# A change to a kernel

A Trainium2 kernel in raw Bass. Each change is traced through the code before it is run; then its result is given, and at the end why.

## The inputs

From the reference program:

~~~python
kernel_name = 'mk_xattn_ffn_d1_seqx_r4_1a9166'
~~~

The reference program's inputs, by name, type and shape:

~~~text
x: float32 [16, 100, 256]
ctx_768: float32 [16, 361, 192]
L0_xattn_Wq: float32 [256, 1024]
L0_xattn_Wkv: float32 [192, 2048]
L0_xattn_Wproj: float32 [1024, 256]
L0_xattn_bproj: float32 [256]
L0_ffn_router_w: float32 [7, 256]
L0_ffn_routing_bias: float32 [7]
L0_ffn_sw1: float32 [704, 256]
L0_ffn_sw2: float32 [256, 704]
L0_ffn_sw3: float32 [704, 256]
L0_ffn_ew1: float32 [7, 704, 256]
L0_ffn_ew2: float32 [7, 256, 704]
L0_ffn_ew3: float32 [7, 704, 256]
~~~

## The kernel

This version passes the check below. Parts that the changes do not touch are left out, as marked.

~~~python
from contextlib import ExitStack
import numpy as np
import concourse.bass as bass
from concourse import mybir
F32 = mybir.dt.float32
F32R = mybir.dt.float32r
U32 = mybir.dt.uint32
I32 = mybir.dt.int32
ACT = mybir.ActivationFunctionType
ALU = mybir.AluOpType
AX = mybir.AxisListType
B, LQ, C = 16, 100, 256
LKV, CTX = 361, 192
H, DK = 16, 64
HD = H * DK
PAIRS = H // 2
STEPS = B * PAIRS
PER = 2 * PAIRS
CC = C // 128
LKE = LKV + 1
KT = 121
NKT = 3
LKP = KT * NKT
LKA = LKP + 1
SCALE = float(DK) ** -0.5
# ... lines 26 to 32 stand in the diff
IR = I - IM
T = 128
NT = (B * LQ + E * (T - 1)) // T
W13 = 2 * I
WROW = CC * W13 + IC * C
XW = C + 2
CHB = 4
CHN = CHB * LQ
CHUNKS = B // CHB
NC_ = (B * LQ + T - 1) // T
SATURATED = 16.64
# ... lines 44 to 46 left out
def const_slice(cst, name):
    at = 0
    for k, n in PARTS.items():
        if k == name:
            return cst[:, at:at + n]
        at += n
def constants():
    q = np.arange(LQ)
    e = np.arange(E)
    row = dict(desc=E - e, jt=T * np.arange(NC_), before=T * (e[None, :] < e[:, None]).reshape(-1),
               upto=(e[None, :] <= e[:, None]).reshape(-1), tidx=np.arange(NT))
# ... lines 58 to 60 left out
def build(nc, x, ylay, wq, wkv, wproj, bproj, eye, router, rbias, experts, consts, out):
    xs_dram = nc.dram_tensor("xs_dram", (NT * T, XW), F32, kind="Internal").ap()
    with ExitStack() as ctx:
        def sb(name, shape, dt=F32):
            return ctx.enter_context(nc.sbuf_tensor(name, shape, dt))
        def sem(name):
            return ctx.enter_context(nc.semaphore(name))
        ident = sb("ident", [128, 128])
        x_sb = sb("x_sb", [LQ, B, C])
        bp_sb = sb("bp_sb", [LQ, C])
        xnT = sb("xnT", [128, CC, B * LQ])
        w_sh = sb("w_sh", [128, WROW])
        expo = sb("expo", [LQ, B])
        stats = sb("stats", [LQ, B, 6])
        mv = sb("mv", [LQ, B, 2])
        rstd = sb("rstd", [LQ, B])
# ... lines 77 to 82 stand in the diff
        wq_sb = sb("wq_sb", [128, CC, HD])
        wp_sb = sb("wp_sb", [128, PAIRS, C])
        w_raw = w_sh[:, 0:4 * HD].rearrange("p (v a n) -> p v a n", v=2, a=2)
        w_hi = sb("w_hi", [128, 2, 2, HD], F32R)
        w_lo = sb("w_lo", [128, 2, 2, HD], F32R)
# ... lines 88 to 94 left out
        v_sb = sb("v_sb", [KT, 2, NKT, HD])
        probs = sb("probs", [LQ, 2, 2, LKA])
        nmax = sb("nmax", [LQ, 2, 2])
        rsum = sb("rsum", [LQ, 2, 2])
        rinv = sb("rinv", [LQ, 2, 2])
# ... lines 100 to 112 stand in the diff
        cmp = sb("cmp", [LQ, E, max(NC_, E, NT)])
        tmp = sb("tmp", [LQ, B, E])
        small = sb("small", [LQ, 12, B])
        ntile = sb("ntile", [LQ, 4, E])
        pos = sb("pos", [LQ, B], U32)
        tile_ex = sb("tile_ex", [1, NT], I32)
        tile_exf = sb("tile_exf", [1, NT])
        xr = sb("xr", [LQ, B, XW])
# ... lines 121 to 132 left out
        ps = ctx.enter_context(nc.psum_tensor("ps", [128, 8, 512], F32))
        ps_s, ps_t = ps[:, 0:2, :], ps[:, 2:4, :]
        ps_o, ps_y, ps_kq, ps_v = (ps[:, i, :] for i in range(4, 8))
        QO = 384
        ld_id, ld_bp, ld_wq, ld_wp = (sem(f"ld_{n}") for n in ("id", "bp", "wq", "wp"))
        ld_x = [sem(f"ld_x{i}") for i in range(4)]
        ld_wkv = [sem("ld_wk"), sem("ld_wv")]
        w_rounded = sem("w_rounded")
        y_loaded = [sem("y_loaded0"), sem("y_loaded1")]
        pads_ready, w_split, y_split = sem("pads_ready"), sem("w_split"), sem("y_split")
        bias_added = sem("bias_added")
        y_step = sem("y_step")
        stat_ready, aggr_ready, rstd_ready, xn_ready = sem("stat_ready"), sem("aggr_ready"), sem("rstd_ready"), sem("xn_ready")
        xt_ready, xnT_ready = sem("xt_ready"), sem("xnT_ready")
        scores_ready, nmax_ready, exp_done, rinv_ready, p_ready = (sem(n) for n in (
            "scores_ready", "nmax_ready", "exp_done", "rinv_ready", "p_ready"))
        pT_in_psum, pT_ready, pv_ready, o_ready, proj_ready, x1_ready = (sem(n) for n in (
            "pT_in_psum", "pT_ready", "pv_ready", "o_ready", "proj_ready", "x1_ready"))
        kq_in_psum, kq_hi_ready, kq_lo_ready, v_in_psum, v_ready = (sem(n) for n in (
            "kq_in_psum", "kq_hi_ready", "kq_lo_ready", "v_in_psum", "v_ready"))
        ld_router, ld_wsh, ld_wex, zero_ready, zero_done = (sem(n) for n in ("ld_router", "ld_wsh", "ld_wex", "zero_ready", "zero_done"))
        stats1, logits_in_psum, lmax_ready, prob_ready, onehot_ready, prefix_ready, tiles_known, pos_ready = (sem(n) for n in (
# ... lines 155 to 160 stand in the diff
            "xsT_in_psum", "xsT_ready", "rgu_in_psum", "rsilu_ready", "rh_ready", "rhT_in_psum", "rhT_ready", "ry_in_psum", "ry_ready", "idx_ready"))
        def each_tile(eng, step):
            step(0, 0)
            with eng.Fori(0, (NT - 3) // 2) as i:
# ... lines 165 to 180 left out
        def static(it):
            return isinstance(it, int)
        def steps_left(it, u, lag=0):
            return not static(it) or 0 <= it * PER + u - lag < STEPS
        @block.sync
        def _(sp):
            sp.dma_start(w_raw[:, 1], wkv[:, 1]).then_inc(ld_wkv[1], 16)
            sp.dma_start(w_raw[:, 0], wkv[:, 0]).then_inc(ld_wkv[0], 16)
            sp.dma_start(ident[:], eye).then_inc(ld_id, 16)
            sp.dma_start(wq_sb[:], wq.rearrange("(k p) n -> p k n", p=128)).then_inc(ld_wq, 16)
            for i in range(1, 4):
                sp.dma_start(x_sb[:, 4 * i:4 * i + 4, :], x.rearrange("b q c -> q b c")[:, 4 * i:4 * i + 4, :]).then_inc(ld_x[i], 16)
            sp.dma_start(y_raw[:, 1], ylay[:, 1]).then_inc(y_loaded[1], 16)
            sp.dma_start(bp_sb[:], bproj.partition_broadcast(LQ)).then_inc(ld_bp, 16)
            sp.dma_start(wp_sb[:], wproj.rearrange("(g p) n -> p g n", p=128)).then_inc(ld_wp, 16)
            sp.dma_start(router_sb[:], router.rearrange("(k p) e -> p k e", p=128)).then_inc(ld_router, 16)
            sp.dma_start(rb_sb[:], rbias.partition_broadcast(LQ)).then_inc(ld_router, 16)
            sp.dma_start(cst[:], consts).then_inc(ld_router, 16)
            sp.wait_ge(w_split, 2)
            sp.dma_start(w_sh[:], experts[0]).then_inc(ld_wsh, 16)
            sp.wait_ge(zero_ready, 1)
            sp.dma_start(xs_dram.rearrange("(t p) c -> p t c", p=T), zeros[:].unsqueeze(1).broadcast_to([T, NT, XW])).then_inc(zero_done, 16)
            def load_y(b, par):
                sp.wait_ge(y_split, b - 1)
                sp.dma_start(y_raw[:, par], ylay[:, bass.ds(b, 1)].rearrange("p a k l -> p (a k) l")).then_inc(y_loaded[par], 16)
            with sp.Fori(1, B // 2) as it:
                for par in range(2):
                    load_y(2 * it + par, par)
            sp.wait_ge(x1_ready, B)
            for e in range(E):
                sp.dma_start(w_ex[:, e, :], experts[e + 1]).then_inc(ld_wex, 16)
            def store_base(c):
                sp.wait_ge(xacc_ready, c * CHB + CHB)
# ... lines 214 to 224 left out
        def _(pool):
# ... lines 226 to 229 left out
            def split_y(b, par):
                pool.wait_ge(y_loaded[par], 8 * (b - par) + 16)
                pool.tensor_tensor(ya_hi[:, par, :], y_raw[:, par, 0, :], one[:].broadcast_to([128, LKA]), ALU.mult)
                pool.tensor_tensor(yb_hl[:, par, :], y_raw[:, par, 1, :], one[:].broadcast_to([128, LKA]), ALU.mult).then_inc(y_step, 1)
                pool.wait_ge(y_step, 2 * b + 1)
                pool.tensor_tensor(ya_lo[:, par, :], y_raw[:, par, 0, :], ya_hi[:, par, :].bitcast(F32), ALU.subtract).then_inc(y_step, 1)
                pool.wait_ge(y_step, 2 * b + 2)
                pool.tensor_tensor(yb_hl[64:128, par, :], y_raw[64:128, par, 1, :], yb_hl[64:128, par, :].bitcast(F32), ALU.subtract).then_inc(y_split, 1)
                pool.wait_ge(y_split, b + 1)
            split_y(0, 0)
            for i, (lo, hi) in enumerate(GROUPS):
                pool.wait_ge(aggr_ready, 2 * i + 2)
# ... lines 242 to 251 stand in the diff
                    b = it * 2 + u // PAIRS
                    pool.wait_ge(kq_in_psum, PAIRS * b + PAIRS)
                    split_y(b + 2, u // PAIRS)
# ... lines 255 to 263 stand in the diff
                pool.indirect_dma_start(out=xs_dram, out_offset=bass.IndirectOffsetOnAxis(ap=pos[:, b:b + 1], axis=0),
                                        in_=xr[:, b, :], in_offset=None).then_inc(xs_written, 16)
            def add_tile(t, par):
                if tile_in(t):
                    pool.wait_ge(ry_ready, t + 1)
                    pool.wait_ge(base_stored, 16 * CHUNKS)
                    pool.indirect_dma_start(out=out.rearrange("b q c -> (b q) c"), out_offset=bass.IndirectOffsetOnAxis(ap=idx[:, par:par + 1], axis=0),
                                            in_=y_out[:, par, :], in_offset=None, bounds_check=B * LQ - 1, oob_is_err=False,
                                            compute_op=ALU.add).then_inc(y_added[par], 16)
            for t in range(NT):
                add_tile(t, t % 2)
            pool.wait_ge(y_added[0], 16 * ((NT + 1) // 2))
            pool.wait_ge(y_added[1], 16 * (NT // 2))
# ... lines 277 to 289 stand in the diff
                for i, (w, a, y) in enumerate(parts):
                    pe.matmul(acc[:, 0:LKE], w[:, 0, a, cols], y[:, par, 0:LKE], start=i == 0, stop=i == 4)
# ... lines 292 to 320 stand in the diff
                more = not static(it) or b + 1 < B
                if steps_left(it, u):
                    if static(it) and n:
                        pe.wait_ge(exp_done, n)
                    elif not static(it):
                        pe.wait_ge(exp_done, n)
                    if not more or (static(it) and it == 0 and u == 0):
                        pe.wait_ge(kq_lo_ready, n + 1)
# ... lines 329 to 344 left out
                if steps_left(it, u, 3):
# ... lines 346 to 349 left out
                    elif go == 0:
                        pe.wait_ge(x1_ready, it * 2 + (u - 3) // PAIRS)
                    last = pe.matmul(ps_y[:LQ, 0:C], oT[:, 1 - buf, :], wp_sb[:, go, :], start=go == 0, stop=go == PAIRS - 1)
                    if go == PAIRS - 1:
                        last.then_inc(proj_ready, 1)
                if steps_left(it, u, 1):
                    pe.wait_ge(p_ready, n)
                    if static(it) and n == 1:
                        pass
                    elif not steps_left(it, u, 2):
                        pe.wait_ge(pT_ready, n - 1)
                    for h in range(2):
# ... lines 362 to 389 stand in the diff
                if not isinstance(i, int) or i >= 2:
                    pe.wait_ge(h_ready, i - 1)
                bank = 2 * (m % 2)
                for side in range(1 if m == IC - 1 else 2):
                    lo = 2 * IM if m == IC - 1 else side * IM + m * 128
                    for k in range(CC):
                        last = pe.matmul(ps[:, bank + side, 0:CHN], w_sh[:, k * W13 + lo:k * W13 + lo + 128],
                                         xnT[:, k, bass.ds(c * CHN, CHN)], start=k == 0, stop=k == CC - 1)
                last.then_inc(gu_in_psum, 1)
            def shared_down(c, first):
                pe.wait_ge(h_ready, c * IC + IC)
                for j in range(CHB):
                    if not (first and j < 2):
                        pe.wait_ge(xacc_ready, c * CHB + j - 1)
                    for m in range(IC):
                        rows = 128 if m < IC - 1 else IR
                        last = pe.matmul(ps[:LQ, 4 + j % 2, 0:C], hT[:rows, m, j * LQ:(j + 1) * LQ],
# ... lines 407 to 416 stand in the diff
                for m in range(IC):
                    shared_up(c, m)
                shared_down(c, False)
            pe.wait_ge(ld_wex, 16 * E)
# ... lines 421 to 428 left out
            def routed(t, par):
# ... lines 430 to 441 left out
                if tile_in(t, 1):
# ... lines 443 to 446 left out
                    for m in range(IC):
                        rows = 128 if m < IC - 1 else IR
# ... lines 449 to 451 left out
                if tile_in(t):
                    pe.wait_ge(rh_ready, t + 1)
                    for m in range(IC):
                        cols = 128 if m < IC - 1 else IR
# ... lines 456 to 458 left out
            pe.wait_ge(tiles_known, 1)
            each_tile(pe, routed)
        @block.scalar
# ... lines 462 to 473 stand in the diff
                    act.activation(kT[0:64, 2 * g + h, :], acc[64 * h:64 * h + 64, 0:LKE], ACT.Copy)
                for h in range(2):
# ... lines 476 to 491 stand in the diff
                more = not static(it) or b + 1 < B
                if steps_left(it, u):
                    act.wait_ge(nmax_ready, n + 1)
# ... lines 495 to 497 left out
                if steps_left(it, u, 2):
                    act.wait_ge(pv_ready, n - 1)
                    for h in range(2):
                        last = act.activation(oT[64 * h:64 * h + 64, buf, :], ps_o[64 * h:64 * h + 64, h * LQ:(h + 1) * LQ], ACT.Copy)
                    last.then_inc(o_ready, 1)
                if more and 1 <= g < 1 + VU:
# ... lines 504 to 513 stand in the diff
                i = c * IC + m
                act.wait_ge(gu_in_psum, i + 1)
                if not isinstance(i, int) or i >= 1:
                    act.wait_ge(h_ready, i)
                rows = 128 if m < IC - 1 else IR
                act.activation(silu[:rows, 0:CHN], ps[:rows, 2 * (m % 2), 0:CHN], ACT.Silu).then_inc(silu_ready, 1)
# ... lines 520 to 525 left out
            def routed(t, par):
                if tile_in(t, 1):
# ... lines 528 to 530 left out
                    act.activation(hT_rt[1 - par][:IR, IC - 1, :], hT_ps[:IR, IC - 1, :], ACT.Copy).then_inc(rhT_ready, 1)
# ... lines 532 to 535 left out
                    act.activation(silu[:, 0:IM], ps_flat[:, 0:IM], ACT.Silu)
                    act.activation(silu[:, IM:I], ps_flat[:, 2 * IM:2 * IM + IR], ACT.Silu).then_inc(rsilu_ready, 1)
            each_tile(act, routed)
# ... lines 539 to 547 stand in the diff
                last.then_inc(stat_ready, 1)
            def variance(i):
                lo, hi = GROUPS[i]
                for b in range(lo, hi):
                    last = dve.bn_aggr(mv[:, b, :], stats[:, b, :])
# ... lines 553 to 569 stand in the diff
                    dve.tensor_tensor(kT[64:128, 2 * g + h, :], acc[64 * h:64 * h + 64, 0:LKE], kT[0:64, 2 * g + h, :].bitcast(F32), ALU.subtract)
                for h in range(2):
                    for half in range(2):
                        rows = slice(64 * half, 64 * half + 64)
# ... lines 574 to 596 stand in the diff
                more = not static(it) or b + 1 < B
                if steps_left(it, u):
                    dve.wait_ge(scores_ready, n + 1)
                    dve.tensor_reduce(nmax[:, buf, :], ps_s[:LQ, :, 0:LKV], AX.X, ALU.max, negate=True).then_inc(nmax_ready, 1)
                bp = it * 2 + (u - 1) // PAIRS
                if (not static(it) or bp + 1 < B) and not (static(it) and n == 0):
                    kq_lo(n + PAIRS, (u - 1) % PAIRS)
                if steps_left(it, u):
                    dve.wait_ge(exp_done, n + 1)
                    dve.reciprocal(rinv[:, buf, :], rsum[:, buf, :]).then_inc(rinv_ready, 1)
# ... lines 607 to 691 stand in the diff
                    dve.tensor_tensor(hT[:, m, :], silu[:, 0:CHN], ps[:, 2 * (m % 2) + 1, 0:CHN], ALU.mult).then_inc(h_ready, 1)
                else:
                    dve.tensor_tensor(hT[:IR, m, :], silu[:IR, 0:CHN], ps[IR:128, 2 * (m % 2), 0:CHN], ALU.mult).then_inc(h_ready, 1)
            def shared_acc(c):
                for j in range(CHB):
                    b = c * CHB + j
# ... lines 698 to 704 stand in the diff
            ps_flat = ps[:].rearrange("p k n -> p (k n)")
            def tile_in_T(t, par):
                dve.wait_ge(xsT_in_psum, t + 1)
                dve.tensor_copy(meta_in[:, par, :], xs[:, par, C:XW])
                dve.tensor_copy(xsT[:, par, :, :], ps[:, 6, 0:CC * T].rearrange("p (k q) -> p k q", k=CC)).then_inc(xsT_ready, 1)
# ... lines 710 to 732 left out
    up = np.concatenate([w1[:IM], w3[:IM], w1[IM:], w3[IM:]]).T
# ... lines 734 to 765 left out
~~~

## The check

Each version is built for the chip and then run in the instruction-level simulator with its race detector on. The run must end, and the outputs must be finite and agree with the reference within bounds. A version can fail by a data race, a semaphore race, a deadlock, NaN or inf, wrong values, a read of memory that it has not written, or a refusal by the build. The simulator fills memory that was never written with NaN and refuses most reads of bytes that still belong to an earlier tile.

## Change 1, to the kernel above

~~~diff
--- before.py
+++ after.py
@@ -26,7 +26,8 @@
 EPS = 1e-5
 VU = 2 * NKT
 GROUPS = ((0, 4), (4, B))
-LATE = {0: [1], 1: [2], 2: [3], 4: [4, 5, 6], 5: [7, 8, 9], 6: [10, 11, 12], 7: [13, 14, 15]}
+V_BANKS = (7, 0, 1)
+KQ_BANKS = (6, 4, 2, 3)
 E, I = 7, 704
 IC = 6
 IM = 640
@@ -77,6 +78,7 @@
         router_sb = sb("router_sb", [128, CC, E])
         rb_sb = sb("rb_sb", [LQ, E])
         cst = sb("cst", [LQ, CN])
+        logit = sb("logit", [LQ, B, E])
         attention = ctx.enter_context(ExitStack())
         def sb(name, shape, dt=F32):
             return attention.enter_context(nc.sbuf_tensor(name, shape, dt))
@@ -100,13 +102,13 @@
         pT = sb("pT", [KT, 2, NKT, 2, LQ])
         oT = sb("oT", [128, 2, LQ])
         xn = sb("xn", [LQ, 2, C])
+        x1T = sb("x1T", [128, CC, LQ])
         zeros = sb("zeros", [128, XW])
         one = sb("one", [128, 1])
         attention.close()
         def sb(name, shape, dt=F32):
             return ctx.enter_context(nc.sbuf_tensor(name, shape, dt))
         w_ex = sb("w_ex", [128, E, WROW])
-        logit = sb("logit", [LQ, B, E])
         key = sb("key", [LQ, B, E])
         onehot = sb("onehot", [LQ, B, E])
         cum = sb("cum", [LQ, 2, B, E])
@@ -155,6 +157,7 @@
             "stats1", "logits_in_psum", "lmax_ready", "prob_ready", "onehot_ready", "prefix_ready", "tiles_known", "pos_ready"))
         gu_in_psum, silu_ready, h_ready, down_ready, xacc_ready = (sem(n) for n in (
             "gu_in_psum", "silu_ready", "h_ready", "down_ready", "xacc_ready"))
+        x1n_ready, aggr1, var1, logit_ready = (sem(n) for n in ("x1n_ready", "aggr1", "var1", "logit_ready"))
         base_stored, xs_written, dve_chain = sem("base_stored"), sem("xs_written"), sem("dve_chain")
         xs_loaded, y_added = [sem("xs_loaded0"), sem("xs_loaded1")], [sem("y_added0"), sem("y_added1")]
         xsT_in_psum, xsT_ready, rgu_in_psum, rsilu_ready, rh_ready, rhT_in_psum, rhT_ready, ry_in_psum, ry_ready, idx_ready = (sem(n) for n in (
@@ -242,10 +245,8 @@
                 pool.tensor_tensor(rstd[:, lo:hi], rstd[:, lo:hi], expo[:, lo:hi], ALU.pow).then_inc(rstd_ready, 1)
             split_y(1, 1)
             pool.wait_ge(ld_bp, 16)
-            pool.wait_ge(xn_ready, B)
-            for b in range(B):
-                last = pool.tensor_tensor(x_sb[:, b, :], x_sb[:, b, :], bp_sb[:], ALU.add)
-            last.then_inc(bias_added, 1)
+            def row_of(b):
+                return x_sb[:, bass.ds(b, 1), :].rearrange("p o c -> p (o c)")
             def step(it, u):
                 n, buf = it * PER + u, u % 2
                 if u % PAIRS == 1 and (not static(it) or it * 2 + u // PAIRS + 2 < B):
@@ -255,9 +256,16 @@
                 if steps_left(it, u):
                     pool.wait_ge(rinv_ready, n + 1)
                     pool.tensor_tensor(probs[:, buf, :, 0:LKV], probs[:, buf, :, 0:LKV], rinv[:, buf, :].unsqueeze(2).broadcast_to([LQ, 2, LKV]), ALU.mult).then_inc(p_ready, 1)
+                b = it * 2 + u // PAIRS
+                if u % PAIRS == 3 and steps_left(it, u):
+                    pool.wait_ge(xn_ready, b + 2)
+                    pool.tensor_tensor(row_of(b), row_of(b), bp_sb[:], ALU.add).then_inc(bias_added, 1)
+                if u % PAIRS == 5 and not (static(b) and b == 0):
+                    pool.wait_ge(var1, b)
+                    pool.tensor_tensor(rstd[:, bass.ds(b - 1, 1)], rstd[:, bass.ds(b - 1, 1)], expo[:, 0:1], ALU.pow).then_inc(rstd_ready, 1)
             each_step(pool, step)
-            pool.wait_ge(aggr_ready, 6)
-            pool.tensor_tensor(rstd[:], rstd[:], expo[:], ALU.pow).then_inc(rstd_ready, 1)
+            pool.wait_ge(var1, B)
+            pool.tensor_tensor(rstd[:, B - 1:B], rstd[:, B - 1:B], expo[:, 0:1], ALU.pow).then_inc(rstd_ready, 1)
             pool.wait_ge(zero_done, 16)
             pool.wait_ge(pos_ready, 1)
             for b in range(B):
@@ -277,13 +285,6 @@
         @block.tensor
         def _(pe):
             pe.wait_ge(ld_id, 16)
-            def transpose_x(b):
-                pe.wait_ge(xn_ready, b + 1)
-                if b >= 2:
-                    pe.wait_ge(xnT_ready, b - 1)
-                for k in range(CC):
-                    last = pe.transpose(ps_t[:, b % 2, k * LQ:(k + 1) * LQ], xn[:, b % 2, k * 128:(k + 1) * 128], ident[:LQ, :LQ])
-                last.then_inc(xt_ready, 1)
             def project_kq(b, g, par, acc=ps_kq):
                 cols = slice(g * 128, (g + 1) * 128)
                 parts = ((w_lo, 0, ya_hi), (w_hi, 0, ya_lo), (w_lo, 1, yb_hl), (w_hi, 1, yb_hl), (w_hi, 0, ya_hi))
@@ -292,29 +293,41 @@
                 for k in range(CC):
                     last = pe.matmul(acc[:, QO:QO + LQ], wq_sb[:, k, cols], xnT[:, k, bass.ds(b * LQ, LQ)], start=k == 0, stop=k == CC - 1)
                 last.then_inc(kq_in_psum, 1)
-            def project_v(i, par):
+            def project_v(i, par, acc=ps_v):
                 j, half = i % NKT, i // NKT
                 rows, cols = slice(j * KT, (j + 1) * KT), slice(512 * half, 512 * half + 512)
                 parts = ((ya_lo, w_hi, 0), (ya_hi, w_lo, 0), (yb_hl, w_lo, 1), (yb_hl, w_hi, 1), (ya_hi, w_hi, 0))
                 for m, (y, w, a) in enumerate(parts):
-                    last = pe.matmul(ps_v[:KT, :], y[:, par, rows], w[:, 1, a, cols], start=m == 0, stop=m == 4)
+                    last = pe.matmul(acc[:KT, :], y[:, par, rows], w[:, 1, a, cols], start=m == 0, stop=m == 4)
                 last.then_inc(v_in_psum, 1)
-            pe.wait_ge(w_split, 1)
             pe.wait_ge(y_split, 1)
             for i in range(VU):
-                if i:
-                    pe.wait_ge(v_ready, i)
-                project_v(i, 0)
-            transpose_x(0)
-            pe.wait_ge(w_split, 2)
+                if i % NKT == 0:
+                    pe.wait_ge(w_split, i // NKT + 1)
+                if i >= len(V_BANKS):
+                    pe.wait_ge(v_ready, i - len(V_BANKS) + 1)
+                project_v(i, 0, ps[:, V_BANKS[i % len(V_BANKS)], :])
+            pe.wait_ge(xn_ready, 2)
+            for k in range(CC):
+                for b in range(2):
+                    last = pe.transpose(ps_y[:, (2 * k + b) * LQ:(2 * k + b + 1) * LQ], xn[:, b, k * 128:(k + 1) * 128], ident[:LQ, :LQ])
+            last.then_inc(xt_ready, 2)
+            pe.wait_ge(w_split, 3)
             pe.wait_ge(ld_wq, 16)
-            pe.wait_ge(xnT_ready, 1)
+            pe.wait_ge(xnT_ready, 2)
             for g in range(PAIRS):
-                if g >= 2:
-                    pe.wait_ge(kq_lo_ready, g - 1)
-                project_kq(0, g, 0, (ps_kq, ps_o)[g % 2])
-                for b in LATE.get(g, []):
-                    transpose_x(b)
+                if g >= len(KQ_BANKS):
+                    pe.wait_ge(kq_lo_ready, g - len(KQ_BANKS) + 1)
+                project_kq(0, g, 0, ps[:, KQ_BANKS[g % len(KQ_BANKS)], :])
+            pe.wait_ge(v_ready, VU)
+            def transpose_x(i):
+                for k in range(CC):
+                    last = pe.transpose(ps_v[:, (2 * k + i) * LQ:(2 * k + i + 1) * LQ], xn[:, i, k * 128:(k + 1) * 128], ident[:LQ, :LQ])
+                return last
+            def route():
+                for k in range(CC):
+                    last = pe.matmul(ps_v[:LQ, 0:E], x1T[:, k, :], router_sb[:, k, :], start=k == 0, stop=k == CC - 1)
+                last.then_inc(logits_in_psum, 1)
             def step(it, u):
                 n, buf, g = it * PER + u, u % 2, u % PAIRS
                 b, par = it * 2 + u // PAIRS, (u // PAIRS) % 2
@@ -362,28 +375,40 @@
                         for j in range(NKT):
                             last = pe.transpose(ps_t[:KT, h, j * LQ:(j + 1) * LQ], probs[:, 1 - buf, h, j * KT:(j + 1) * KT], ident[:LQ, :LQ])
                     last.then_inc(pT_in_psum, 1)
+                if g == 0 and not (static(b) and b < 2):
+                    pe.wait_ge(xnT_ready, b + 2)
+                    if static(b) and b == B:
+                        pe.wait_ge(ld_router, 48)
+                    route()
                 if more and 1 <= g < 1 + VU:
                     pe.wait_ge(v_ready, VU * (b + 1) + g - 1)
+                    if g == 1 and not (static(b) and b < 2):
+                        pe.wait_ge(logit_ready, b - 1)
                     project_v(g - 1, 1 - par)
+                if g == PAIRS - 1:
+                    if more:
+                        pe.wait_ge(v_ready, VU * (b + 2))
+                    else:
+                        pe.wait_ge(logit_ready, b - 1)
+                    if not (static(b) and b + 2 >= B):
+                        pe.wait_ge(xn_ready, b + 3)
+                        last = transpose_x(0)
+                    if not (static(b) and b == 0):
+                        pe.wait_ge(x1n_ready, b)
+                        last = transpose_x(1)
+                    last.then_inc(xt_ready, 1)
                 if more and steps_left(it, u):
                     if g == 0:
                         pe.wait_ge(y_split, b + 2)
+                        pe.wait_ge(xnT_ready, b + 2)
                     pe.wait_ge(kq_lo_ready, n + PAIRS)
                     project_kq(b + 1, g, 1 - par)
             each_step(pe, step)
-            for b in range(B):
-                pe.wait_ge(xn_ready, B + b + 1)
-                if b >= 2:
-                    pe.wait_ge(xnT_ready, B + b - 1)
-                for k in range(CC):
-                    last = pe.transpose(ps_t[:, b % 2, k * LQ:(k + 1) * LQ], xr[:, b, k * 128:(k + 1) * 128], ident[:LQ, :LQ])
-                last.then_inc(xt_ready, 1)
-            pe.wait_ge(ld_router, 48)
-            for b in range(B):
-                pe.wait_ge(xnT_ready, B + b + 1)
-                for k in range(CC):
-                    last = pe.matmul(ps[:LQ, 6, b * 8:b * 8 + E], xnT[:, k, b * LQ:(b + 1) * LQ], router_sb[:, k, :], start=k == 0, stop=k == CC - 1)
-            last.then_inc(logits_in_psum, 1)
+            pe.wait_ge(logit_ready, B - 1)
+            pe.wait_ge(x1n_ready, B)
+            transpose_x(1).then_inc(xt_ready, 1)
+            pe.wait_ge(xnT_ready, B + 3)
+            route()
             pe.wait_ge(ld_wsh, 16)
             def shared_up(c, m):
                 i = c * IC + m
@@ -407,10 +432,13 @@
                                          w_sh[:rows, CC * W13 + m * C:CC * W13 + (m + 1) * C], start=m == 0, stop=m == IC - 1)
                     last.then_inc(down_ready, 1)
             shared_up(0, 0)
+            shared_up(0, 1)
+            shared_up(0, 2)
             pe.wait_ge(onehot_ready, 1)
+            pe.wait_ge(logit_ready, B)
             pe.matmul(ps[:LQ, 7, 0:B * E], const_slice(cst, "tri"), onehot[:].rearrange("p b e -> p (b e)"), start=True, stop=True)
             pe.matmul(ps[:LQ, 7, 128:128 + B * E], const_slice(cst, "ones"), onehot[:].rearrange("p b e -> p (b e)"), start=True, stop=True).then_inc(prefix_ready, 1)
-            for m in range(1, IC):
+            for m in range(3, IC):
                 shared_up(0, m)
             shared_down(0, True)
             with pe.Fori(1, CHUNKS) as c:
@@ -462,12 +490,12 @@
         def _(act):
             act.dma_start(y_raw[:, 0], ylay[:, 0]).then_inc(y_loaded[0], 16)
             act.dma_start(x_sb[:, 0:4, :], x.rearrange("b q c -> q b c")[:, 0:4, :]).then_inc(ld_x[0], 16)
-            for i in (1, 0):
-                act.wait_ge(ld_wkv[i], 16)
-                act.activation(w_hi[:, i], w_raw[:, i], ACT.Copy).then_inc(w_rounded, 1)
-            def copy_xT(b):
-                act.wait_ge(xt_ready, b + 1)
-                act.activation(xnT[:, :, b * LQ:(b + 1) * LQ], ps_t[:, b % 2, 0:CC * LQ].rearrange("p (k q) -> p k q", k=CC), ACT.Copy).then_inc(xnT_ready, 1)
+            act.wait_ge(ld_wkv[1], 16)
+            for half in range(2):
+                cols = slice(512 * half, 512 * half + 512)
+                act.activation(w_hi[:, 1, :, cols], w_raw[:, 1, :, cols], ACT.Copy).then_inc(w_rounded, 1)
+            act.wait_ge(ld_wkv[0], 16)
+            act.activation(w_hi[:, 0], w_raw[:, 0], ACT.Copy).then_inc(w_rounded, 1)
             def kq_hi(n1, g, acc=ps_kq):
                 act.wait_ge(kq_in_psum, n1)
                 for h in range(2):
@@ -476,16 +504,20 @@
                     for half in range(2):
                         last = act.activation(q_hi[64 * half:64 * half + 64, 2 * g + h, :], acc[64 * h:64 * h + 64, QO:QO + LQ], ACT.Copy, scale=SCALE)
                 last.then_inc(kq_hi_ready, 1)
-            def v_copy(n1, i, par):
+            def v_copy(n1, i, par, acc=ps_v):
                 act.wait_ge(v_in_psum, n1)
-                act.activation(v_sb[:, par, i % NKT, 512 * (i // NKT):512 * (i // NKT) + 512], ps_v[:KT, :], ACT.Copy).then_inc(v_ready, 1)
+                act.activation(v_sb[:, par, i % NKT, 512 * (i // NKT):512 * (i // NKT) + 512], acc[:KT, :], ACT.Copy).then_inc(v_ready, 1)
             for i in range(VU):
-                v_copy(i + 1, i, 0)
-            copy_xT(0)
+                v_copy(i + 1, i, 0, ps[:, V_BANKS[i % len(V_BANKS)], :])
+            act.wait_ge(xt_ready, 2)
+            act.activation(xnT[:, :, 0:2 * LQ], ps_y[:, 0:4 * LQ].rearrange("p (k q) -> p k q", k=CC), ACT.Copy).then_inc(xnT_ready, 2)
             for g in range(PAIRS):
-                kq_hi(g + 1, g, (ps_kq, ps_o)[g % 2])
-                for b in LATE.get(g, []):
-                    copy_xT(b)
+                kq_hi(g + 1, g, ps[:, KQ_BANKS[g % len(KQ_BANKS)], :])
+            def copy_xT(i, b):
+                x_t = ps_v[:, 0:4 * LQ].rearrange("p (k i q) -> p k i q", k=CC, i=2)[:, :, i, :]
+                if i == 1:
+                    act.activation(x1T[:], x_t, ACT.Copy)
+                return act.activation(xnT[:, :, bass.ds(b * LQ, LQ)], x_t, ACT.Copy)
             def step(it, u):
                 n, buf, g = it * PER + u, u % 2, u % PAIRS
                 b, par = it * 2 + u // PAIRS, (u // PAIRS) % 2
@@ -504,10 +536,16 @@
                     v_copy(VU * (b + 1) + g, g - 1, 1 - par)
                 if more and steps_left(it, u):
                     kq_hi(n + PAIRS + 1, g)
+                if g == PAIRS - 1:
+                    act.wait_ge(xt_ready, b + 3)
+                    if not (static(b) and b + 2 >= B):
+                        last = copy_xT(0, b + 2)
+                    if not (static(b) and b == 0):
+                        last = copy_xT(1, b - 1)
+                    last.then_inc(xnT_ready, 1)
             each_step(act, step)
-            for b in range(B):
-                act.wait_ge(xt_ready, B + b + 1)
-                act.activation(xnT[:, :, b * LQ:(b + 1) * LQ], ps_t[:, b % 2, 0:CC * LQ].rearrange("p (k q) -> p k q", k=CC), ACT.Copy).then_inc(xnT_ready, 1)
+            act.wait_ge(xt_ready, B + 3)
+            copy_xT(1, B - 1).then_inc(xnT_ready, 1)
             act.wait_ge(lmax_ready, 1)
             act.activation(small[:, 1, :], small[:, 0, :], ACT.Exp, scale=-1.0).then_inc(prob_ready, 1)
             def shared_silu(c, m):
@@ -539,9 +577,10 @@
         @block.vector
         def _(dve):
             dve.memset(expo[:], -0.5)
-            for i in range(2):
-                dve.wait_ge(w_rounded, i + 1)
-                dve.tensor_tensor(w_lo[:, 1 - i], w_raw[:, 1 - i], w_hi[:, 1 - i].bitcast(F32), ALU.subtract).then_inc(w_split, 1)
+            for half in range(2):
+                cols = slice(512 * half, 512 * half + 512)
+                dve.wait_ge(w_rounded, half + 1)
+                dve.tensor_tensor(w_lo[:, 1, :, cols], w_raw[:, 1, :, cols], w_hi[:, 1, :, cols].bitcast(F32), ALU.subtract).then_inc(w_split, 1)
             def moments(lo, hi):
                 for b in range(lo, hi):
                     last = dve.bn_stats(stats[:, b, :], x_sb[:, b, :])
@@ -553,17 +592,20 @@
                 last.then_inc(aggr_ready, 1)
                 dve.wait_ge(aggr_ready, 2 * i + 1)
                 dve.tensor_scalar(rstd[:, lo:hi], mv[:, lo:hi, 1], EPS, None, ALU.add).then_inc(aggr_ready, 1)
-            def normalise(b):
-                if b >= 2:
-                    dve.wait_ge(xt_ready, b - 1)
-                dve.tensor_scalar(xn[:, b % 2, :], x_sb[:, b, :], mv[:, b, 0:1], rstd[:, b:b + 1], ALU.subtract, ALU.mult).then_inc(xn_ready, 1)
+            def row_of(b):
+                return x_sb[:, bass.ds(b, 1), :].rearrange("p o c -> p (o c)")
+            def normalise(b, i, ready):
+                mean = mv[:, bass.ds(b, 1), 0:1].rearrange("p o s -> p (o s)")
+                dve.tensor_scalar(xn[:, i, :], row_of(b), mean, rstd[:, bass.ds(b, 1)], ALU.subtract, ALU.mult).then_inc(ready, 1)
             dve.wait_ge(ld_x[0], 16)
             moments(0, 4)
             dve.wait_ge(stat_ready, 1)
             variance(0)
+            dve.wait_ge(w_rounded, 3)
+            dve.tensor_tensor(w_lo[:, 0], w_raw[:, 0], w_hi[:, 0].bitcast(F32), ALU.subtract).then_inc(w_split, 1)
             dve.wait_ge(rstd_ready, 1)
-            normalise(0)
-            normalise(1)
+            for b in range(2):
+                normalise(b, b, xn_ready)
             def kq_lo(n1, g, acc=ps_kq):
                 dve.wait_ge(kq_hi_ready, n1)
                 for h in range(2):
@@ -574,23 +616,27 @@
                         last = dve.scalar_tensor_tensor(q_lo[rows, 2 * g + h, :], acc[64 * h:64 * h + 64, QO:QO + LQ], SCALE, q_hi[rows, 2 * g + h, :].bitcast(F32), ALU.mult, ALU.subtract)
                 last.then_inc(kq_lo_ready, 1)
             for g in range(PAIRS):
-                kq_lo(g + 1, g, (ps_kq, ps_o)[g % 2])
-                if g < 2:
-                    normalise(2 + g)
-                if g < 3:
-                    dve.wait_ge(ld_x[g + 1], 16)
-                    moments(4 * g + 4, 4 * g + 8)
-                if g == 2:
+                if 2 <= g < 5:
+                    dve.wait_ge(ld_x[g - 1], 16)
+                    moments(4 * g - 4, 4 * g)
+                if g == PAIRS - 2:
                     dve.wait_ge(stat_ready, 4)
                     variance(1)
-                    dve.wait_ge(rstd_ready, 2)
-                    normalise(4)
-                    normalise(5)
-                if g >= 4:
-                    for b in LATE[g]:
-                        if b + 2 < B:
-                            normalise(b + 2)
+                kq_lo(g + 1, g, ps[:, KQ_BANKS[g % len(KQ_BANKS)], :])
             dve.wait_ge(pads_ready, 1)
+            dve.wait_ge(ld_router, 48)
+            def x1_stats(b):
+                dve.wait_ge(x1_ready, b + 1)
+                dve.bn_stats(stats[:, bass.ds(b, 1), :].rearrange("p o s -> p (o s)"), row_of(b)).then_inc(stats1, 1)
+            def x1_moments(b):
+                dve.wait_ge(stats1, b + 1)
+                dve.bn_aggr(mv[:, bass.ds(b, 1), :].rearrange("p o s -> p (o s)"), stats[:, bass.ds(b, 1), :].rearrange("p o s -> p (o s)")).then_inc(aggr1, 1)
+            def x1_variance(b):
+                dve.wait_ge(aggr1, b + 1)
+                dve.tensor_scalar(rstd[:, bass.ds(b, 1)], mv[:, bass.ds(b, 1), 1:2].rearrange("p o s -> p (o s)"), EPS, None, ALU.add).then_inc(var1, 1)
+            def take_logits(b):
+                dve.wait_ge(logits_in_psum, b + 1)
+                dve.tensor_tensor(logit[:, bass.ds(b, 1), :].rearrange("p o e -> p (o e)"), ps_v[:LQ, 0:E], rb_sb[:], ALU.add).then_inc(logit_ready, 1)
             def step(it, u):
                 n, buf, g = it * PER + u, u % 2, u % PAIRS
                 b = it * 2 + u // PAIRS
@@ -607,85 +653,50 @@
                 if steps_left(it, u, 1):
                     dve.wait_ge(pT_in_psum, n)
                     dve.tensor_copy(pT[:, 1 - buf, :, :, :].rearrange("p j h q -> p h j q"), ps_t[:KT, :, 0:NKT * LQ].rearrange("p h (j q) -> p h j q", j=NKT)).then_inc(pT_ready, 1)
-                if steps_left(it, u, 3) and (u - 3) % PAIRS == PAIRS - 1:
-                    bo = it * 2 + (u - 3) // PAIRS
-                    dve.wait_ge(proj_ready, bo + 1)
-                    if static(it) and it == 0 and u == PAIRS + 2:
-                        dve.wait_ge(bias_added, 1)
-                    dve.tensor_tensor(x_sb[:, bass.ds(bo, 1), :].rearrange("p o c -> p (o c)"), x_sb[:, bass.ds(bo, 1), :].rearrange("p o c -> p (o c)"), ps_y[:LQ, 0:C], ALU.add).then_inc(x1_ready, 1)
-                    dve.wait_ge(x1_ready, bo + 1)
-                    dve.bn_stats(stats[:, bass.ds(bo, 1), :].rearrange("p o s -> p (o s)"), x_sb[:, bass.ds(bo, 1), :].rearrange("p o c -> p (o c)")).then_inc(stats1, 1)
+                bo = b - 1
+                if not (static(b) and b == 0):
+                    if g == 2:
+                        dve.wait_ge(proj_ready, b)
+                        dve.wait_ge(bias_added, b)
+                        dve.tensor_tensor(row_of(bo), row_of(bo), ps_y[:LQ, 0:C], ALU.add).then_inc(x1_ready, 1)
+                    if g == 3:
+                        x1_stats(bo)
+                    if g == 4:
+                        x1_moments(bo)
+                    if g == 5:
+                        x1_variance(bo)
+                if g == 6:
+                    if static(it) and b == 1:
+                        dve.wait_ge(rstd_ready, 3)
+                    if not (static(b) and b + 2 >= B):
+                        dve.wait_ge(xt_ready, b + 2)
+                        normalise(b + 2, 0, xn_ready)
+                    if not (static(b) and b == 0):
+                        dve.wait_ge(rstd_ready, b + 2)
+                        dve.wait_ge(xt_ready, b + 2)
+                        normalise(bo, 1, x1n_ready)
+                if g == 0 and not (static(b) and b < 2):
+                    take_logits(b - 2)
             each_step(dve, step)
             def link(ins):
                 chain[0] += 1
                 ins.then_inc(dve_chain, 1)
                 dve.wait_ge(dve_chain, chain[0])
             chain = [0]
-            dve.wait_ge(stats1, B)
-            for b in range(B):
-                last = dve.bn_aggr(mv[:, b, :], stats[:, b, :])
-            last.then_inc(aggr_ready, 1)
-            dve.wait_ge(aggr_ready, 5)
-            dve.tensor_scalar(rstd[:], mv[:, :, 1], EPS, None, ALU.add).then_inc(aggr_ready, 1)
-            dve.wait_ge(rstd_ready, 3)
-            for b in range(B):
-                dve.tensor_scalar(xr[:, b, 0:C], x_sb[:, b, :], mv[:, b, 0:1], rstd[:, b:b + 1], ALU.subtract, ALU.mult).then_inc(xn_ready, 1)
+            last_b = B - 1
+            x1_stats(last_b)
+            x1_moments(last_b)
+            x1_variance(last_b)
+            dve.wait_ge(rstd_ready, B + 2)
+            dve.wait_ge(xt_ready, B + 2)
+            normalise(last_b, 1, x1n_ready)
+            take_logits(last_b)
             def over_e(v):
                 return v.unsqueeze(2).broadcast_to([LQ, B, E])
             def over_b(v):
                 return v.unsqueeze(1).broadcast_to([LQ, B, E])
             lmax, ex, kmax, dmax, prob, tw, cs, pos_f = (small[:, i, :] for i in range(8))
             desc = const_slice(cst, "desc")
-            dve.wait_ge(logits_in_psum, 1)
-            link(dve.tensor_tensor(logit[:], ps[:LQ, 6, 0:B * 8].rearrange("p (b e) -> p b e", b=B)[:, :, 0:E], over_b(rb_sb[:]), ALU.add))
-            link(dve.tensor_scalar(logit[:], logit[:], 50.0, -50.0, ALU.min, ALU.max))
-            dve.tensor_reduce(lmax, logit[:], AX.X, ALU.max).then_inc(lmax_ready, 1)
-            dve.wait_ge(lmax_ready, 1)
-            dve.tensor_scalar(key[:], logit[:], SATURATED, None, ALU.min)
-            link(dve.tensor_scalar(kmax, lmax, SATURATED, None, ALU.min))
-            link(dve.tensor_tensor(tmp[:], key[:], over_e(kmax), ALU.is_equal))
-            link(dve.tensor_tensor(tmp[:], tmp[:], over_b(desc), ALU.mult))
-            link(dve.tensor_reduce(dmax, tmp[:], AX.X, ALU.max))
-            dve.tensor_tensor(onehot[:], over_b(desc), over_e(dmax), ALU.is_equal).then_inc(onehot_ready, 1)
-            dve.wait_ge(prob_ready, 1)
-            link(dve.tensor_scalar(ex, ex, 1.0, None, ALU.add))
-            link(dve.reciprocal(prob, ex))
-            link(dve.tensor_scalar(prob, prob, 1e-8, 1.0, ALU.max, ALU.min))
-            link(dve.tensor_scalar(tw, prob, 0.5, 1e-8, ALU.add, ALU.add))
-            link(dve.tensor_scalar(tw, tw, 0.5, 2.0, ALU.max, ALU.min))
-            link(dve.reciprocal(tw, tw))
-            link(dve.tensor_scalar(cs, tw, 0.5, None, ALU.mult))
-            link(dve.tensor_tensor(xr[:, :, C], prob, tw, ALU.mult))
-            link(dve.tensor_copy(xr[:, :, C + 1], const_slice(cst, "ids")))
-            dve.wait_ge(prefix_ready, 1)
-            before = ps[:LQ, 7, 0:B * E].rearrange("p (b e) -> p b e", b=B)
-            count = ps[:LQ, 7, 128:128 + B * E].rearrange("p (b e) -> p b e", b=B)
-            link(dve.tensor_copy(cum[:, 0], count))
-            side, s = 0, 1
-            while s < B:
-                dve.tensor_copy(cum[:, 1 - side, 0:s, :], cum[:, side, 0:s, :])
-                link(dve.tensor_tensor(cum[:, 1 - side, s:B, :], cum[:, side, s:B, :], cum[:, side, 0:B - s, :], ALU.add))
-                side, s = 1 - side, 2 * s
-            upto, ranks = cum[:, side], cum[:, 1 - side]
-            tiles, start_row, end_tile = (ntile[:, i, :] for i in range(3))
-            link(dve.tensor_tensor(cmp[:, :, 0:NC_], upto[:, B - 1, :].unsqueeze(2).broadcast_to([LQ, E, NC_]),
-                                   const_slice(cst, "jt").unsqueeze(1).broadcast_to([LQ, E, NC_]), ALU.is_gt))
-            link(dve.tensor_reduce(tiles, cmp[:, :, 0:NC_], AX.X, ALU.add))
-            for name, to in (("before", start_row), ("upto", end_tile)):
-                link(dve.tensor_tensor(cmp[:, :, 0:E], const_slice(cst, name).rearrange("p (a b) -> p a b", a=E),
-                                       tiles.unsqueeze(1).broadcast_to([LQ, E, E]), ALU.mult))
-                link(dve.tensor_reduce(to, cmp[:, :, 0:E], AX.X, ALU.add))
-            over = cmp[:].rearrange("p a b -> p (a b)")[0:1, 0:NT * E].rearrange("p (t e) -> p t e", t=NT)
-            link(dve.tensor_tensor(over, end_tile[0:1].unsqueeze(1).broadcast_to([1, NT, E]),
-                                   const_slice(cst, "tidx")[0:1].unsqueeze(2).broadcast_to([1, NT, E]), ALU.is_le))
-            link(dve.tensor_reduce(tile_exf[:], over, AX.X, ALU.add))
-            dve.tensor_scalar(tile_ex[:], tile_exf[:], float(E - 1), None, ALU.min).then_inc(tiles_known, 1)
-            link(dve.tensor_tensor(ranks, upto, before, ALU.add))
-            link(dve.tensor_tensor(ranks, ranks, count, ALU.subtract))
-            link(dve.tensor_tensor(ranks, ranks, over_b(start_row), ALU.add))
-            link(dve.tensor_tensor(ranks, ranks, onehot[:], ALU.mult))
-            link(dve.tensor_reduce(pos_f, ranks, AX.X, ALU.add))
-            dve.tensor_copy(pos[:], pos_f).then_inc(pos_ready, 1)
             def shared_h(c, m):
                 dve.wait_ge(silu_ready, c * IC + m + 1)
                 if m < IC - 1:
@@ -698,7 +709,67 @@
                     dve.wait_ge(down_ready, b + 1)
                     x_b = x_sb[:, bass.ds(b, 1), :].rearrange("p o c -> p (o c)")
                     dve.scalar_tensor_tensor(x_b, ps[:LQ, 4 + j % 2, 0:C], cs[:, bass.ds(b, 1)], x_b, ALU.mult, ALU.add).then_inc(xacc_ready, 1)
-            with dve.Fori(0, CHUNKS) as c:
+            dve.wait_ge(logit_ready, B)
+            link(dve.tensor_scalar(logit[:], logit[:], 50.0, -50.0, ALU.min, ALU.max))
+            dve.tensor_reduce(lmax, logit[:], AX.X, ALU.max).then_inc(lmax_ready, 1)
+            shared_h(0, 0)
+            dve.wait_ge(lmax_ready, 1)
+            dve.tensor_scalar(key[:], logit[:], SATURATED, None, ALU.min)
+            link(dve.tensor_scalar(kmax, lmax, SATURATED, None, ALU.min))
+            link(dve.tensor_tensor(tmp[:], key[:], over_e(kmax), ALU.is_equal))
+            link(dve.tensor_tensor(tmp[:], tmp[:], over_b(desc), ALU.mult))
+            link(dve.tensor_reduce(dmax, tmp[:], AX.X, ALU.max))
+            dve.tensor_tensor(onehot[:], over_b(desc), over_e(dmax), ALU.is_equal).then_inc(onehot_ready, 1)
+            shared_h(0, 1)
+            dve.wait_ge(prob_ready, 1)
+            link(dve.tensor_scalar(ex, ex, 1.0, None, ALU.add))
+            link(dve.reciprocal(prob, ex))
+            link(dve.tensor_scalar(prob, prob, 1e-8, 1.0, ALU.max, ALU.min))
+            link(dve.tensor_scalar(tw, prob, 0.5, 1e-8, ALU.add, ALU.add))
+            link(dve.tensor_scalar(tw, tw, 0.5, 2.0, ALU.max, ALU.min))
+            link(dve.reciprocal(tw, tw))
+            link(dve.tensor_scalar(cs, tw, 0.5, None, ALU.mult))
+            link(dve.tensor_tensor(xr[:, :, C], prob, tw, ALU.mult))
+            link(dve.tensor_copy(xr[:, :, C + 1], const_slice(cst, "ids")))
+            shared_h(0, 2)
+            dve.wait_ge(prefix_ready, 1)
+            before = ps[:LQ, 7, 0:B * E].rearrange("p (b e) -> p b e", b=B)
+            count = ps[:LQ, 7, 128:128 + B * E].rearrange("p (b e) -> p b e", b=B)
+            link(dve.tensor_copy(cum[:, 0], count))
+            side, s = 0, 1
+            while s < B:
+                dve.tensor_copy(cum[:, 1 - side, 0:s, :], cum[:, side, 0:s, :])
+                link(dve.tensor_tensor(cum[:, 1 - side, s:B, :], cum[:, side, s:B, :], cum[:, side, 0:B - s, :], ALU.add))
+                side, s = 1 - side, 2 * s
+            shared_h(0, 3)
+            upto, ranks = cum[:, side], cum[:, 1 - side]
+            tiles, start_row, end_tile = (ntile[:, i, :] for i in range(3))
+            link(dve.tensor_tensor(cmp[:, :, 0:NC_], upto[:, B - 1, :].unsqueeze(2).broadcast_to([LQ, E, NC_]),
+                                   const_slice(cst, "jt").unsqueeze(1).broadcast_to([LQ, E, NC_]), ALU.is_gt))
+            link(dve.tensor_reduce(tiles, cmp[:, :, 0:NC_], AX.X, ALU.add))
+            for name, to in (("before", start_row), ("upto", end_tile)):
+                link(dve.tensor_tensor(cmp[:, :, 0:E], const_slice(cst, name).rearrange("p (a b) -> p a b", a=E),
+                                       tiles.unsqueeze(1).broadcast_to([LQ, E, E]), ALU.mult))
+                link(dve.tensor_reduce(to, cmp[:, :, 0:E], AX.X, ALU.add))
+            shared_h(0, 4)
+            for b in range(B // 2):
+                dve.tensor_scalar(xr[:, b, 0:C], x_sb[:, b, :], mv[:, b, 0:1], rstd[:, b:b + 1], ALU.subtract, ALU.mult)
+            shared_h(0, 5)
+            for b in range(B // 2, B):
+                dve.tensor_scalar(xr[:, b, 0:C], x_sb[:, b, :], mv[:, b, 0:1], rstd[:, b:b + 1], ALU.subtract, ALU.mult)
+            over = cmp[:].rearrange("p a b -> p (a b)")[0:1, 0:NT * E].rearrange("p (t e) -> p t e", t=NT)
+            link(dve.tensor_tensor(over, end_tile[0:1].unsqueeze(1).broadcast_to([1, NT, E]),
+                                   const_slice(cst, "tidx")[0:1].unsqueeze(2).broadcast_to([1, NT, E]), ALU.is_le))
+            link(dve.tensor_reduce(tile_exf[:], over, AX.X, ALU.add))
+            dve.tensor_scalar(tile_ex[:], tile_exf[:], float(E - 1), None, ALU.min).then_inc(tiles_known, 1)
+            link(dve.tensor_tensor(ranks, upto, before, ALU.add))
+            link(dve.tensor_tensor(ranks, ranks, count, ALU.subtract))
+            link(dve.tensor_tensor(ranks, ranks, over_b(start_row), ALU.add))
+            link(dve.tensor_tensor(ranks, ranks, onehot[:], ALU.mult))
+            link(dve.tensor_reduce(pos_f, ranks, AX.X, ALU.add))
+            dve.tensor_copy(pos[:], pos_f).then_inc(pos_ready, 1)
+            shared_acc(0)
+            with dve.Fori(1, CHUNKS) as c:
                 for m in range(IC):
                     shared_h(c, m)
                 shared_acc(c)
~~~

### Trace

1. Hunks in order.
 - `LATE` goes; `V_BANKS = (7, 0, 1)` and `KQ_BANKS = (6, 4, 2, 3)` arrive.
 - `logit` moves ahead of the attention stack; `x1T` [128,2,100] joins the attention buffers; new semaphores `x1n_ready, aggr1, var1, logit_ready`.
 - Pool: the bias add and the `pow` move into the step loop, one batch row at a time.
 - PE: V banks rotate, and `w_split` is waited on at 1, 2 and 3. Batch 0/1 transposes go to bank 5; later transposes and `route()` use bank 7. The old transposes and router loop go.
 - ACT: `w_hi[:, 1]` is rounded in two column halves, then `w_hi[:, 0]`, so `w_rounded` reaches 3. `copy_xT` fills `xnT` and `x1T`.
 - DVE: `w_lo` is made in three pieces, so `w_split` reaches 3. Normalisation, x1 moments and logits are spread over steps, and routing is interleaved with `shared_h`.
 - The sync block has no hunk.

2. Startup weights. ACT issues two halves with `act.activation(w_hi[:, 1, :, cols], w_raw[:, 1, :, cols], ACT.Copy).then_inc(w_rounded, 1)`, then waits for `ld_wkv[0]` and issues `act.activation(w_hi[:, 0], w_raw[:, 0], ACT.Copy).then_inc(w_rounded, 1)`. DVE increments `w_split` to 1 and 2 for the V halves. It then waits for `ld_x[0]`, runs `moments(0, 4)` and `variance(0)`, waits `w_rounded, 3`, and writes `w_lo[:, 0]` from `w_raw[:, 0]`, taking `w_split` to 3.

3. Who else waits on `w_split`? PE waits 1 at V trip 0, 2 at trip 3, and 3 before K/Q, which matches. The sync queue still holds `sp.wait_ge(w_split, 2)` followed by `sp.dma_start(w_sh[:], experts[0]).then_inc(ld_wsh, 16)`. Before the change 2 meant both V and K were split; now it means only both halves of V.

4. Do the bytes overlap? `w_raw = w_sh[:, 0:4 * HD]` is 4096 columns, and `WROW` is 2·1408 + 6·256 = 4352 columns. With `v=2, a=2`, index v = 0 is columns 0 to 2047. The expert load therefore overwrites all of `w_raw[:, 0]`.

5. Does anything else hold that load back? The sync queue's only earlier instructions are DMA starts, with no completion wait. At `w_split` = 2, DVE's read of `w_raw[:, 0]` is certainly still to come, since it is the third increment. ACT's read waits only for `ld_wkv[0]`, which the sync queue never waits on. The Trainium skill's DMA page says DMAs on one engine or queue are not ordered in their writes and that the completion semaphore is the ordering. So even the `w_raw[:, 0]` load itself is unordered with the `w_sh` load. Other traffic queued ahead may delay the bytes, but that orders nothing. This is a race on SBUF near the start.

6. Pool bias add. Every b runs `pool.wait_ge(xn_ready, b + 2)` at u % 8 = 3. `xn_ready` gets 2 from batches 0 and 1, then one for each `normalise(b + 2, 0, xn_ready)` with b = 0 to 13, which is 16 in all. At b = 0 the wait asks 2; at b = 1 it asks 3, given by step b = 0, g = 6; at b = 14 it asks 16. At b = 15 it asks 17. Could another line add one? `normalise(bo, 1, x1n_ready)` increments a different semaphore, and no other printed line increments `xn_ready`. Pool would stop at b = 15, starving `p_ready` and `bias_added`: a second fault, after some 120 steps.

7. `rstd_ready`: 2 from the groups, then `b` = 1 to 15 gives 17, and the tail gives 18. DVE waits `b + 2` = 3 at b = 1 and `B + 2` = 18 at the end. `normalise(2)` at b = 0 needs `rstd[2]`, in group 0; `normalise(4)` at b = 2 follows the wait for 3. The counts agree.

8. `xt_ready` and `xnT_ready`: both start at 2 and gain 1 at g = 7 of each b, reaching 18, then 19 at the tail. ACT waits `b + 3`; PE at b = 1, g = 0 waits `xnT_ready` 3, given at b = 0. DVE's `xt_ready, b + 2` before rewriting `xn[:, 0]` covers the previous transpose. The numbers balance.

9. Bank 7. V copies, transposes and logits share `ps_v`. At g = 7 PE waits `v_ready, VU * (b + 2)`; `route()` waits `xnT_ready, b + 2`; the next `project_v` at g = 1 waits `logit_ready, b - 1`, which is 1 at b = 2. Each reuse has a wait on the last reader.

10. KQ banks at startup. Trip g = 4 waits `kq_lo_ready` 1 before bank 6 again, and trip 5 waits 2 for bank 4. ACT reads precede `kq_lo` through `kq_hi_ready`. Banks 2 and 3 are free because the first transposes moved to bank 5. V uses banks 7, 0 and 1, with trip 3 waiting `v_ready` 1. These hold.

11. Routing tail. `shared_up(0, 2)` waits `h_ready` 1, and `shared_h(0, 0)` is issued before `onehot`, so PE does not circle there. The `prefix` matmuls wait `logit_ready, B` before taking bank 7. `logits_in_psum` gets 15 from b = 2 to 16 and 1 from the tail, which matches `take_logits`.

12. Space grows by 800 bytes for `x1T` and 448 for `logit` in the attention phase; the total cannot be formed because the sizes in lines 88 to 94 are left out. The new Pool operands, `row_of(b)` with `bp_sb` and `rstd` with `expo`, are SBUF only, as Pool requires.

13. Ranking. Two faults stand: the stale `w_split, 2` on the expert load, which leaves a write to `w_raw[:, 0]` unordered with ACT's and DVE's reads at startup, and the `xn_ready` wait for 17 against a total of 16 at the last batch. The first lies in the opening instructions and exists on every schedule as a missing order; the second comes only at b = 15. The forecast is that the race detector stops on the `w_sh` load, with a hang waiting behind it.

Verdict before the run: it fails with a data race (chance of passing: 2 in 100).

### Result

The version failed with a data race.

~~~text
RaceCondition: Single-core race (core 0)
WRITE(w_sh) without proper synchronization with prior op WRITE(w_sh) that updates ld_wk to 16, but this WRITE only waited on ld_wk >= 0. Both are SDMA packets (numbered per (queue, engine) ring, over the whole run, in the order their producers registered them): prior is packets on HWDGE queue of SP (qSPDynamicHW) engines 0,1,2,3,4,5,6,7,8,9,10,11,12,13,14,15 (#1 on engine 0); current is packets on HWDGE queue of SP (qSPDynamicHW) engines 0,1,2,3,4,5,6,7,8,9,10,11,12,13,14,15 (#13 on engine 0): same ring (engine 0), but no packet from #1 up to (not including) #13 carries DMB or WB, and a bit on [cut]
Prior Instruction I-53 :  SP DMACopy out=[dt.float32@w_sh_set:[[4352, 128], [1, 2048]]] in=[dt.float32@wkv_set:[[4096, 128], [1, 2048]]] queue=qSPDynamicHW mode=Copy oob_is_err=True cce_op=AluOpType.bypass single_packet=False ant_dge_precooked=True  update:S[ld_wk]+=16
Current Instruction I-66 :  SP DMACopy wait:S[w_split]>=2 out=[dt.float32@w_sh_set:[[4352, 128], [1, 4352]]] in=[dt.float32@experts_set:[[4352, 128], [1, 4352]]] queue=qSPDynamicHW mode=Copy oob_is_err=True cce_op=AluOpType.bypass single_packet=False ant_dge_precooked=True  update:S[ld_wsh]+=16
~~~

## Trying a fix

Steps 3 to 5 found this fault: I-66, waiting for `w_split` 2, writes `w_sh` unordered with I-53, whose `ld_wk` reaches 16. Count 3 supplies that order and covers both readers. Step 6's count, 17 against 16, is mended too: row b needs only `b + 1`.

~~~diff
--- before.py
+++ after.py
@@ -200,5 +200,5 @@
             sp.dma_start(rb_sb[:], rbias.partition_broadcast(LQ)).then_inc(ld_router, 16)
             sp.dma_start(cst[:], consts).then_inc(ld_router, 16)
-            sp.wait_ge(w_split, 2)
+            sp.wait_ge(w_split, 3)
             sp.dma_start(w_sh[:], experts[0]).then_inc(ld_wsh, 16)
             sp.wait_ge(zero_ready, 1)
@@ -259,5 +259,5 @@
                 b = it * 2 + u // PAIRS
                 if u % PAIRS == 3 and steps_left(it, u):
-                    pool.wait_ge(xn_ready, b + 2)
+                    pool.wait_ge(xn_ready, b + 1)
                     pool.tensor_tensor(row_of(b), row_of(b), bp_sb[:], ALU.add).then_inc(bias_added, 1)
                 if u % PAIRS == 5 and not (static(b) and b == 0):
~~~

The third `w_split` follows `w_rounded` 3, which follows `ld_wkv[0]`, so load, ACT read and DVE read all precede the expert load. No cycle arises, since none of them needs `w_sh` refilled. `normalise(b)` makes `xn_ready` `b + 1`, at most 16. The remaining risk is late buffers laid over `xn`, `x1T` or `zeros`, whose offsets rest on left-out lines; a pass is likelier than not. Chance of passing: 76 in 100.

The patched version passed the check.

The pass bears out both counts together: neither hunk was run alone, so the hang at 17 was never shown, and the patched version was not run on a chip. The patch cures the race. It gives up starting the expert load before the K split, an overlap the shared bytes never allowed. Waiting for `ld_wkv[0]` in the sync block would order the reported pair but leave DVE's later read of `w_raw[:, 0]` open.

## Why change 1 failed

Sharing a ring does not order two DMAs' writes, a rule from the Trainium skill's DMA page. Before the change the second `w_split` followed `w_lo[:, 0]`, and so ACT's wait on `ld_wkv[0]`; that protected these lines.

A chip is exposed too: late K bytes could land over the expert weights, or the load could overwrite K before DVE's read, which is always after count 2. Whether the timing bites is not run.

The trace in hindsight. The forecast was right. Step 3 decided it, with step 4's overlap and step 5's remark that the `w_raw[:, 0]` load itself is unordered, which is the very pair reported. The reads by ACT and DVE it also named are real, but the message does not name them.

Step 6 recounts: 2 plus 14 increments against a wait for 17. That hang was not run. The patched version lacks it: it waits `b + 1`, still after row b is normalised. Steps 6 to 9 and 11 rest partly on `each_step`, some of whose lines are left out.

To carry over. When a change splits a producer's work into more increments of a semaphore, recheck every waiter on it, also in engine blocks without a hunk: the old count may no longer cover the last piece, here the one whose buffer a DMA reuses.
